# First full adaLN attention and int8 feed-forward kernel in raw Bass, with hand-placed semaphores across a setup block and a per-batch block

A Trainium2 kernel in raw Bass, reviewed for correctness before it was run.

## The reference

~~~python
import numpy as np
import jax
import jax.numpy as jnp
def _softmax(x, axis=-1):
    return jax.nn.softmax(x, axis=axis)
def _gelu(x):
    return jax.nn.gelu(x, approximate=True)
def _silu(x):
    return jax.nn.silu(x)
def _sigmoid(x):
    return jax.nn.sigmoid(x)
def _layernorm(x, axis=-1, eps=1e-05):
    m = jnp.mean(x, axis=axis, keepdims=True)
    v = jnp.var(x, axis=axis, keepdims=True)
    return (x - m) / jnp.sqrt(v + eps)
def _scatter_add(tgt, idx, src, axis=0):
    return tgt.at[idx].add(src)
def _segment_sum(src, seg, n):
    return jax.ops.segment_sum(src, seg, n)
kernel_name = 'mk_adaln_ffn_d1_seqx_r2_cee904'
def setup_inputs(seed: int=0):
    np.random.seed(seed)
    _w = jnp.asarray
    def _rec_inputs():
        import jax
        import jax.numpy as jnp
        _rk = jax.random.key(seed)
        x = -0.0002928 + 1 * jax.random.normal(jax.random.fold_in(_rk, 1), (16, 512, 512), jnp.float32)
        _lenS = 512 - jax.random.randint(jax.random.fold_in(_rk, 7), (16,), 0, max(1, 512 // 4) + 1, jnp.int32)
        _lenS2 = 512 - jax.random.randint(jax.random.fold_in(_rk, 8), (16,), 0, max(1, 512 // 4) + 1, jnp.int32)
        cond_256 = -0.106481 + 1.03144 * jax.random.normal(jax.random.fold_in(_rk, 12), (16, 128), jnp.float32)
        _validS = jnp.arange(512)[None, :] < _lenS[:, None]
        _validS2 = jnp.arange(512)[None, :] < _lenS2[:, None]
        _causal = jnp.tril(jnp.ones((512, 512), dtype=bool))
        mask_SxS_bk1 = jnp.broadcast_to(_validS[0:1, :], (512, 512))
        return (x, cond_256, mask_SxS_bk1)
    x, cond_256, mask_SxS_bk1 = _rec_inputs()
    def _L0_cond_setup():
        import jax, jax.numpy as jnp
        import numpy as np
        EPS = 1e-06
        key = jax.random.key(seed)
        ks = jax.random.split(key, 8)
        B, S, E, C = (2, 1024, 512, 128)
        x = jax.random.normal(ks[0], (B, S, E), dtype=jnp.float32)
        mask = jnp.triu(jnp.ones((S, S), dtype=bool), k=1)
        conditioning = jax.random.normal(ks[1], (B, C), dtype=jnp.float32)
        sc = 1.0 / np.sqrt(E)
        Wq = jax.random.normal(ks[2], (E, E), dtype=jnp.float32) * sc
        Wk = jax.random.normal(ks[3], (E, E), dtype=jnp.float32) * sc
        Wv = jax.random.normal(ks[4], (E, E), dtype=jnp.float32) * sc
        Wo = jax.random.normal(ks[5], (E, E), dtype=jnp.float32) * sc
        rms_scale = jnp.ones((E,), dtype=jnp.float32)
        Wc = jax.random.normal(ks[6], (2 * E, C), dtype=jnp.float32) * 0.02
        bc = jax.random.normal(ks[7], (2 * E,), dtype=jnp.float32) * 0.02
        return {'x': x, 'mask': mask, 'conditioning': conditioning, 'Wq': Wq, 'Wk': Wk, 'Wv': Wv, 'Wo': Wo, 'rms_scale': rms_scale, 'Wc': Wc, 'bc': bc}
    _L0_cond_all = _L0_cond_setup()
    _L0_cond_in = {k: v for k, v in _L0_cond_all.items() if k in ('Wq', 'Wk', 'Wv', 'Wo', 'rms_scale', 'Wc', 'bc')}
    del _L0_cond_all
    def _L0_ffn_setup():
        import jax, jax.numpy as jnp
        import numpy as np
        INT8_MAX = 127.0
        def _absmax_scale(x, axes):
            amax = jnp.max(jnp.abs(x), axis=axes, keepdims=True)
            return jnp.maximum(amax, 1e-12) / INT8_MAX
        key = jax.random.key(seed)
        k1, k2 = jax.random.split(key)
        lhs = jax.random.normal(k1, (4, 4096, 512), dtype=jnp.float32)
        rhs = jax.random.normal(k2, (512, 512), dtype=jnp.float32)
        return {'lhs': lhs, 'rhs': rhs}
    _L0_ffn_all = _L0_ffn_setup()
    _L0_ffn_in = {k: v for k, v in _L0_ffn_all.items() if k in ('rhs',)}
    del _L0_ffn_all
    return {'x': x, 'cond_256': cond_256, 'mask_SxS_bk1': mask_SxS_bk1, 'L0_cond_Wq': _L0_cond_in['Wq'], 'L0_cond_Wk': _L0_cond_in['Wk'], 'L0_cond_Wv': _L0_cond_in['Wv'], 'L0_cond_Wo': _L0_cond_in['Wo'], 'L0_cond_rms_scale': _L0_cond_in['rms_scale'], 'L0_cond_Wc': _L0_cond_in['Wc'], 'L0_cond_bc': _L0_cond_in['bc'], 'L0_ffn_rhs': _L0_ffn_in['rhs']}
def reference(x, cond_256, mask_SxS_bk1, L0_cond_Wq, L0_cond_Wk, L0_cond_Wv, L0_cond_Wo, L0_cond_rms_scale, L0_cond_Wc, L0_cond_bc, L0_ffn_rhs):
    import jax
    import jax.numpy as jnp
    def _L0_cond_ref(x, mask, conditioning, Wq, Wk, Wv, Wo, rms_scale, Wc, bc):
        import jax, jax.numpy as jnp
        import numpy as np
        EPS = 1e-06
        B, S, E = x.shape
        H = 16
        D = E // H
        scale = D ** (-0.5)
        def proj(W):
            return (x @ W.T).reshape(B, S, H, D).transpose(0, 2, 1, 3)
        q, k, v = (proj(Wq), proj(Wk), proj(Wv))
        scores = jnp.einsum('bhsd,bhtd->bhst', q, k) * scale
        scores = jnp.where(mask[None, None, :, :], -jnp.inf, scores)
        attn = jax.nn.softmax(scores, axis=-1)
        out = jnp.einsum('bhst,bhtd->bhsd', attn, v)
        out = out.transpose(0, 2, 1, 3).reshape(B, S, E)
        out = out @ Wo.T
        rms = jnp.sqrt(jnp.mean(out * out, axis=-1, keepdims=True) + EPS)
        xn = out / rms * rms_scale
        mod = jax.nn.silu(conditioning) @ Wc.T + bc
        shift, sc = jnp.split(mod, 2, axis=-1)
        xn = xn * (1.0 + sc[:, None, :]) + shift[:, None, :]
        return xn
    def _L0_ffn_ref(lhs, rhs):
        import jax, jax.numpy as jnp
        import numpy as np
        INT8_MAX = 127.0
        def _absmax_scale(x, axes):
            amax = jnp.max(jnp.abs(x), axis=axes, keepdims=True)
            return jnp.maximum(amax, 1e-12) / INT8_MAX
        lhs_scale = _absmax_scale(lhs, (2,))
        rhs_scale = _absmax_scale(rhs, (0,))
        q_lhs = jnp.clip(jnp.round(lhs / lhs_scale), -INT8_MAX, INT8_MAX).astype(jnp.int8)
        q_rhs = jnp.clip(jnp.round(rhs / rhs_scale), -INT8_MAX, INT8_MAX).astype(jnp.int8)
        acc = jax.lax.dot_general(q_lhs, q_rhs, (((2,), (0,)), ((), ())), preferred_element_type=jnp.int32)
        return acc.astype(jnp.float32) * lhs_scale * rhs_scale
    x = x + _L0_ffn_ref(_L0_cond_ref(x, mask_SxS_bk1, cond_256, L0_cond_Wq, L0_cond_Wk, L0_cond_Wv, L0_cond_Wo, L0_cond_rms_scale, L0_cond_Wc, L0_cond_bc), L0_ffn_rhs)
    return x
_drawn_inputs = setup_inputs
def setup_inputs(seed=0):
    import zlib
    import numpy as np
    out = dict(_drawn_inputs(seed))
    spreads = {'L0_cond_rms_scale': (1.0, 0.2)}
    factors = {}
    for name, (base, spread) in spreads.items():
        noise = np.random.default_rng([zlib.crc32(name.encode()), seed]).standard_normal(out[name].shape)
        drawn = base * np.exp(spread * noise) if base else spread * noise
        out[name] = jnp.asarray(drawn.astype(out[name].dtype))
    for name, factor in factors.items():
        out[name] = (out[name] * factor).astype(out[name].dtype)
    return out
~~~

## The kernel

A first version; none has passed the check yet.

The setup block transposes the four projection weights, splits them into float32r high and low parts, quantises `rhs` per column, and writes the conditioning gain and shift rows to DRAM. The second block loops over the sixteen batches on every engine. It computes Q, K and V with three-product float32r matmuls, then software-pipelines sixty-four head and row-tile units through scores, masked softmax, transpose and value product. The tail of each batch applies the output projection, RMS norm, modulation, int8 quantisation, the bf16 integer matmul, dequantisation and the residual add.

~~~python
import concourse.bass as bass
from concourse import mybir
from contextlib import ExitStack
def adaln_ffn_kernel(nc, x, cond, mask, wq, wk, wv, wo, rms_scale, wc, bc, rhs, out):
    f32, f32r, bf16 = mybir.dt.float32, mybir.dt.float32r, mybir.dt.bfloat16
    u8, i32 = mybir.dt.uint8, mybir.dt.int32
    ALU, ACT, AX = mybir.AluOpType, mybir.ActivationFunctionType, mybir.AxisListType
    P = 128
    B, S, E = x.shape
    C = cond.shape[1]
    H = 16
    D = E // H
    ST, KC = S // P, E // P
    HG = P // D
    SCALE = float(D) ** -0.5
    EPS, TINY, QMAX = 1e-6, 1e-12, 127.0
    NEG = -1e30
    FLOOR = -1e29
    ROUND = 12582912.0
    mod_rows = nc.dram_tensor("mod_rows", [B, 1, 2 * E], f32, kind="Internal").ap()
    ctx = ExitStack()
    with ctx:
        def sb(name, shape, dt, scope=ctx):
            return scope.enter_context(nc.sbuf_tensor(name, shape, dt))
        def sem(name):
            return ctx.enter_context(nc.semaphore(name))
        def need(eng, s, value):
            if not isinstance(value, int) or value > 0:
                eng.wait_ge(s, value)
        bank = [ctx.enter_context(nc.psum_tensor(f"bank{i}", [P, 512], f32)) for i in range(8)]
        WT = sb("WT", [P, 4, 2, KC, E], f32r)
        WQ, WK, WV, WO = range(4)
        rhs_q = sb("rhs_q", [P, KC, E], bf16)
        rhs_scale = sb("rhs_scale", [P, E], f32)
        ident = sb("ident", [P, P], f32)
        ident_b = sb("ident_b", [P, P], bf16)
        rounder = sb("rounder", [P, 1], f32)
        minus_half = sb("minus_half", [P, 1], f32)
        mask8 = sb("mask8", [P, ST, S], u8)
        gain_shift = sb("gain_shift", [P, 2 * E], f32)
        sq_junk = sb("sq_junk", [P, E], bf16)
        ssq = sb("ssq", [P, 2], f32)
        meansq = sb("meansq", [P, 2], f32)
        rinv = sb("rinv", [P, 2], f32)
        xm = sb("xm", [P, 2, E], f32)
        amax = sb("amax", [P, 2], f32)
        row_scale = sb("row_scale", [P, 2], f32)
        row_inv = sb("row_inv", [P, 2], f32)
        yr = sb("yr", [P, E], f32)
        q = sb("q", [P, 2, E], bf16)
        qT = sb("qT", [P, 2, KC, P], bf16)
        xres = sb("xres", [P, 2, E], f32)
        O_hi = sb("O_hi", [P, KC, S], f32r)
        O_lo = sb("O_lo", [P, KC, S], f32r)
        t_wo, t_sq, t_v, t_rinv, t_xm, t_xn = (sem(f"t_{n}") for n in ("wo", "sq", "v", "rinv", "xm", "xn"))
        t_am, t_ls, t_rs, t_y, t_q, t_qtr, t_qT, t_ff, t_z, t_o = (
            sem(f"t_{n}") for n in ("am", "ls", "rs", "y", "q", "qtr", "qT", "ff", "z", "o"))
        t_gs = sem("t_gs")
        t_xr = [sem("t_xr0"), sem("t_xr1")]
        t_st = [sem("t_st0"), sem("t_st1")]
        def hi(m, k):
            return WT[:, m, 0, k, :]
        def lo(m, k):
            return WT[:, m, 1, k, :]
        def product3(pe, out_ap, lhs_hi, lhs_lo, rhs_hi, rhs_lo, chunks):
            for c in range(chunks):
                pe.matmul(out_ap, lhs_hi(c), rhs_hi(c), start=(c == 0), stop=False)
                pe.matmul(out_ap, lhs_hi(c), rhs_lo(c), start=False, stop=False)
                last = pe.matmul(out_ap, lhs_lo(c), rhs_hi(c), start=False, stop=(c == chunks - 1))
            return last
        def tail_wo(pe, b, t, psum):
            last = product3(nc.tensor, psum[:, :], lambda c: O_hi[:, c, t * P:(t + 1) * P],
                            lambda c: O_lo[:, c, t * P:(t + 1) * P],
                            lambda c: hi(WO, c), lambda c: lo(WO, c), KC)
            last.then_inc(t_wo, 1)
        def tail_square(act, b, t, psum):
            act.wait_ge(t_wo, b * ST + t + 1)
            nc.scalar.activation(sq_junk[:, :], psum[:, :], ACT.Square,
                                 accum_out=ssq[:, t % 2:t % 2 + 1]).then_inc(t_sq, 1)
        def tail_rinv(pool, b, t):
            s = slice(t % 2, t % 2 + 1)
            pool.wait_ge(t_sq, b * ST + t + 1)
            nc.gpsimd.tensor_scalar(meansq[:, s], ssq[:, s], 1.0 / E, EPS, ALU.mult, ALU.add).then_inc(t_v, 1)
            pool.wait_ge(t_v, b * ST + t + 1)
            nc.gpsimd.tensor_tensor(rinv[:, s], meansq[:, s], minus_half[:, :], ALU.pow).then_inc(t_rinv, 1)
        def tail_gain(dve, b, t, psum, batches_before):
            s = slice(t % 2, t % 2 + 1)
            dve.wait_ge(t_rinv, b * ST + t + 1)
            if t == 0:
                dve.wait_ge(t_gs, b * 16 + 16)
            need(dve, t_st[t % 2], b * 32 + 16 * (t // 2))
            nc.vector.scalar_tensor_tensor(xm[:, t % 2, :], psum[:, :], rinv[:, s], gain_shift[:, 0:E],
                                           ALU.mult, ALU.mult).then_inc(t_xm, 1)
        def tail_shift(pool, b, t):
            pool.wait_ge(t_xm, b * ST + t + 1)
            nc.gpsimd.tensor_tensor(xm[:, t % 2, :], xm[:, t % 2, :], gain_shift[:, E:2 * E],
                                    ALU.add).then_inc(t_xn, 1)
        def tail_scales(dve, b, t):
            s = slice(t % 2, t % 2 + 1)
            n = b * ST + t + 1
            dve.wait_ge(t_xn, n)
            nc.vector.tensor_reduce(amax[:, s], xm[:, t % 2, :], AX.X, ALU.max,
                                    apply_absolute_value=True).then_inc(t_am, 1)
            dve.wait_ge(t_am, n)
            nc.vector.tensor_scalar(row_scale[:, s], amax[:, s], TINY, 1.0 / QMAX,
                                    ALU.max, ALU.mult).then_inc(t_ls, 1)
            dve.wait_ge(t_ls, n)
            nc.vector.reciprocal(row_inv[:, s], row_scale[:, s]).then_inc(t_rs, 1)
        def tail_round(act, b, t):
            s = slice(t % 2, t % 2 + 1)
            act.wait_ge(t_rs, b * ST + t + 1)
            need(act, t_q, b * ST + t)
            nc.scalar.activation(yr[:, :], xm[:, t % 2, :], ACT.Identity, bias=rounder[:, :],
                                 scale=row_inv[:, s]).then_inc(t_y, 1)
        def tail_quant(dve, b, t):
            dve.wait_ge(t_y, b * ST + t + 1)
            need(dve, t_qtr, b * ST + t - 1)
            nc.vector.tensor_scalar(q[:, t % 2, :], yr[:, :], ROUND, None, ALU.subtract).then_inc(t_q, 1)
        def tail_q_transpose(pe, b, t, psum):
            pe.wait_ge(t_q, b * ST + t + 1)
            pb = psum[:, 0:E // 2].bitcast(bf16)
            for c in range(KC):
                last = nc.tensor.transpose(pb[:, c * P:(c + 1) * P], q[:, t % 2, c * P:(c + 1) * P], ident_b[:, :])
            last.then_inc(t_qtr, 1)
        def tail_q_copy(dve, b, t, psum):
            dve.wait_ge(t_qtr, b * ST + t + 1)
            need(dve, t_ff, b * ST + t - 1)
            pb = psum[:, 0:E // 2].bitcast(bf16)
            nc.vector.tensor_copy(qT[:, t % 2, :, :].rearrange("p c s -> p (c s)"), pb).then_inc(t_qT, 1)
        def tail_ffn(pe, b, t, psum):
            pe.wait_ge(t_qT, b * ST + t + 1)
            for c in range(KC):
                last = nc.tensor.matmul(psum[:, :], qT[:, t % 2, c, :], rhs_q[:, c, :],
                                        start=(c == 0), stop=(c == KC - 1))
            last.then_inc(t_ff, 1)
        def tail_dequant(dve, b, t, psum):
            dve.wait_ge(t_ff, b * ST + t + 1)
            nc.vector.scalar_tensor_tensor(xm[:, t % 2, :], psum[:, :], row_scale[:, t % 2:t % 2 + 1],
                                           rhs_scale[:, :], ALU.mult, ALU.mult).then_inc(t_z, 1)
        def tail_residual(pool, b, t):
            pool.wait_ge(t_z, b * ST + t + 1)
            pool.wait_ge(t_xr[t % 2], b * 32 + 16 * (t // 2) + 16)
            nc.gpsimd.tensor_tensor(xm[:, t % 2, :], xm[:, t % 2, :], xres[:, t % 2, :],
                                    ALU.add).then_inc(t_o, 1)
        def tail_load_residual(sp, b, t):
            src = x[b, t * P:(t + 1) * P, :]
            need(sp, t_o, b * ST + t - 1)
            sp.dma_start(xres[:, t % 2, :], src).then_inc(t_xr[t % 2], 16)
        def tail_store(sp, b, t):
            dst = out[b, t * P:(t + 1) * P, :]
            sp.wait_ge(t_o, b * ST + t + 1)
            sp.dma_start(dst, xm[:, t % 2, :]).then_inc(t_st[t % 2], 16)
        def tail_load_gains(sp, b):
            src = mod_rows[b].partition_broadcast(P)
            need(sp, t_xn, b * ST)
            sp.dma_start(gain_shift[:, :], src).then_inc(t_gs, 16)
        w_in = [sem(f"w_in{i}") for i in range(5)]
        w_tr, w_hi, w_lo = sem("w_tr"), sem("w_hi"), sem("w_lo")
        small_in, mask_in, mod_out = sem("small_in"), sem("mask_in"), sem("mod_out")
        const_ready, half_ready = sem("const_ready"), sem("half_ready")
        r_am, r_ls, r_inv, r_y, r_q, r_qtr, r_done = (sem(f"r_{n}") for n in ("am", "ls", "inv", "y", "q", "qtr", "done"))
        r_diag, r_bc, r_scale = sem("r_diag"), sem("r_bc"), sem("r_scale")
        c_exp, c_chain, c_tr, c_cp = sem("c_exp"), sem("c_chain"), sem("c_tr"), sem("c_cp")
        c_wtr, c_wcp, c_mm, c_mod = sem("c_wtr"), sem("c_wcp"), sem("c_mm"), sem("c_mod")
        m_bf, m_cnt, m_chain, flag_ready = sem("m_bf"), sem("m_cnt"), sem("m_chain"), sem("flag_ready")
        setup_done = sem("setup_done")
        flag = sb("flag", [1, 1], i32)
        valid = sb("valid", [P, 1], f32)
        gather = sb("gather", [P, P], f32)
        valid_sel = sb("valid_sel", [P, KC, D], f32)
        scope = ExitStack()
        stage = sb("stage", [P, 2, KC, E], f32, scope)
        wcs = sb("wcs", [P, 2 * KC, C], f32, scope)
        wcT = sb("wcT", [P, 2 * E], f32, scope)
        cond_s = sb("cond_s", [B, C], f32, scope)
        cond_e = sb("cond_e", [B, C], f32, scope)
        condT = sb("condT", [P, B], f32, scope)
        bc_s = sb("bc_s", [B, 2 * E], f32, scope)
        rms_s = sb("rms_s", [B, E], f32, scope)
        mod_s = sb("mod_s", [B, 2 * E], f32, scope)
        mask_b = sb("mask_b", [P, ST, S], bf16, scope)
        ones_b = sb("ones_b", [P, P], bf16, scope)
        ones_f = sb("ones_f", [P, P], f32, scope)
        r_amax = sb("r_amax", [P, KC], f32, scope)
        r_lscale = sb("r_lscale", [P, KC], f32, scope)
        r_linv = sb("r_linv", [P, KC], f32, scope)
        r_yr = sb("r_yr", [P, KC, E], f32, scope)
        r_qn = sb("r_qn", [P, KC, E], bf16, scope)
        r_dg = sb("r_dg", [P, KC, P], f32, scope)
        left = sb("left", [P, S], f32, scope)
        prod = sb("prod", [P, P], f32, scope)
        sums = sb("sums", [P, 8], f32, scope)
        sel0 = sb("sel0", [P, KC, D], f32, scope)
        weights = [wq, wk, wv, wo, rhs]
        with nc.Block() as block:
            @block.sync
            def _(sp):
                def natural(w):
                    return w.rearrange("(c p) n -> p c n", p=P)
                sp.dma_start(stage[:, 0, :, :], natural(wq)).then_inc(w_in[0], 16)
                sp.dma_start(stage[:, 1, :, :], natural(wk)).then_inc(w_in[1], 16)
                sp.dma_start(mask8[:, :, :], natural(mask)).then_inc(mask_in, 16)
                sp.dma_start(cond_s[:, :], cond).then_inc(small_in, 16)
                sp.dma_start(wcs[:, :, :], natural(wc)).then_inc(small_in, 16)
                sp.dma_start(bc_s[:, :], bc.rearrange("(o n) -> o n", o=1).partition_broadcast(B)).then_inc(small_in, 16)
                sp.dma_start(rms_s[:, :], rms_scale.rearrange("(o n) -> o n", o=1).partition_broadcast(B)).then_inc(small_in, 16)
                for i in range(2, 5):
                    sp.wait_ge(w_tr, 4 * (i - 1))
                    sp.dma_start(stage[:, i % 2, :, :], natural(weights[i])).then_inc(w_in[i], 16)
                sp.wait_ge(c_mod, 3)
                sp.dma_start(mod_rows.rearrange("b o n -> (b o) n"), mod_s[:, :]).then_inc(mod_out, 16)
                sp.wait_ge(mod_out, 16)
            @block.gpsimd
            def _(pool):
                for m in (ident, ident_b):
                    nc.gpsimd.memset(m[:, :], 0.0).then_inc(half_ready, 1)
                pool.wait_ge(half_ready, 2)
                for m in (ident, ident_b):
                    nc.gpsimd.affine_select(out=m[:, :], in_=m[:, :], compare_op=ALU.not_equal, fill=1.0,
                                            base=0, pattern=[[-1, P]], channel_multiplier=1).then_inc(const_ready, 1)
            @block.vector
            def _(dve):
                chain = [0]
                def linked(s, ins):
                    chain[0] += 1
                    ins.then_inc(s, 1)
                    dve.wait_ge(s, chain[0])
                nc.vector.memset(rounder[:, :], ROUND)
                nc.vector.memset(minus_half[:, :], -0.5)
                nc.vector.memset(ones_f[:, :], 1.0)
                nc.vector.memset(ones_b[:, :], 1.0).then_inc(const_ready, 1)
                nc.vector.memset(sel0[:, :, :], 0.0).then_inc(c_chain, 1)
                dve.wait_ge(c_chain, 1)
                for g in range(KC):
                    nc.vector.memset(sel0[:, g, g:g + 1], 1.0)
                nc.vector.memset(sel0[:, 0, KC:D], 1.0).then_inc(c_chain, 1)
                dve.wait_ge(mask_in, 16)
                nc.vector.tensor_copy(mask_b[:, :, :], mask8[:, :, :]).then_inc(m_bf, 1)
                dve.wait_ge(c_exp, 1)
                linked(m_chain, nc.vector.tensor_scalar_add(cond_e[:, :], cond_e[:, :], 1.0))
                linked(m_chain, nc.vector.reciprocal(cond_e[:, :], cond_e[:, :]))
                nc.vector.tensor_tensor(cond_s[:, :], cond_s[:, :], cond_e[:, :], ALU.mult).then_inc(c_cp, 1)
                dve.wait_ge(c_tr, 1)
                nc.vector.tensor_copy(condT[:, :], bank[4][:, 0:B]).then_inc(c_cp, 1)
                for h in range(2):
                    dve.wait_ge(c_wtr, h + 1)
                    nc.vector.tensor_copy(wcT[:, h * E:(h + 1) * E], bank[5 + h][:, :]).then_inc(c_wcp, 1)
                dve.wait_ge(c_mm, 2)
                nc.vector.tensor_tensor(mod_s[:, E:2 * E], bank[5][0:B, :], bc_s[:, 0:E], ALU.add).then_inc(c_mod, 1)
                nc.vector.tensor_tensor(mod_s[:, 0:E], bank[6][0:B, :], bc_s[:, E:2 * E], ALU.add).then_inc(c_mod, 1)
                dve.wait_ge(c_mod, 2)
                nc.vector.scalar_tensor_tensor(mod_s[:, 0:E], mod_s[:, 0:E], 1.0, rms_s[:, :],
                                               ALU.add, ALU.mult).then_inc(c_mod, 1)
                dve.wait_ge(m_cnt, 1)
                last_keys = slice(S - P, S)
                linked(m_chain, nc.vector.tensor_scalar(left[:, :], bank[7][:, :], -1.0, float(S), ALU.mult, ALU.add))
                linked(m_chain, nc.vector.tensor_tensor(prod[:, :], bank[7][:, last_keys], left[:, last_keys], ALU.mult))
                nc.vector.reduce_sum(sums[:, 0:1], left[:, 0:S - P], AX.X)
                nc.vector.reduce_sum(sums[:, 2:3], left[:, last_keys], AX.X)
                linked(m_chain, nc.vector.reduce_sum(sums[:, 1:2], prod[:, :], AX.X))
                nc.vector.tensor_tensor(flag[:, :], sums[0:1, 0:1], sums[0:1, 1:2], ALU.add).then_inc(flag_ready, 1)
                linked(m_chain, nc.vector.tensor_scalar(sums[:, 3:4], sums[:, 2:3], float(S), None, ALU.max))
                linked(m_chain, nc.vector.reciprocal(sums[:, 4:5], sums[:, 3:4]))
                linked(m_chain, nc.vector.tensor_scalar(valid[:, :], bank[4][:, 32:33], -1.0 / S, 1.0, ALU.mult, ALU.add))
                linked(m_chain, nc.vector.scalar_tensor_tensor(prod[:, :], bank[7][:, last_keys], sums[:, 4:5],
                                                               ident[:, :], ALU.mult, ALU.add))
                nc.vector.tensor_scalar(gather[:, :], prod[:, :], valid[:, :], None, ALU.mult)
                dve.wait_ge(c_chain, 2)
                nc.vector.tensor_scalar(valid_sel[:, :, :], sel0[:, :, :], valid[:, :], None, ALU.mult)
                for m in range(4):
                    for k in range(KC):
                        u = 4 * m + k
                        dve.wait_ge(w_hi, u + 1)
                        nc.vector.tensor_tensor(lo(m, k), bank[u % 4][:, :], hi(m, k).bitcast(f32),
                                                ALU.subtract).then_inc(w_lo, 1)
                for c in range(KC):
                    dve.wait_ge(w_tr, 17 + c)
                    nc.vector.tensor_reduce(r_amax[:, c:c + 1], bank[c][:, :], AX.X, ALU.max,
                                            apply_absolute_value=True).then_inc(r_am, 1)
                dve.wait_ge(r_am, KC)
                nc.vector.tensor_scalar(r_lscale[:, :], r_amax[:, :], TINY, 1.0 / QMAX, ALU.max, ALU.mult).then_inc(r_ls, 1)
                dve.wait_ge(r_ls, 1)
                nc.vector.reciprocal(r_linv[:, :], r_lscale[:, :]).then_inc(r_inv, 1)
                for c in range(KC):
                    last = nc.vector.tensor_scalar(r_dg[:, c, :], ident[:, :], r_lscale[:, c:c + 1], None, ALU.mult)
                last.then_inc(r_diag, 1)
                for c in range(KC):
                    dve.wait_ge(r_y, c + 1)
                    nc.vector.tensor_scalar(r_qn[:, c, :], r_yr[:, c, :], ROUND, None, ALU.subtract).then_inc(r_q, 1)
                dve.wait_ge(r_bc, 1)
                nc.vector.tensor_copy(rhs_scale[:, :], bank[4][:, :]).then_inc(r_scale, 1)
                for k in range(KC):
                    dve.wait_ge(r_qtr, k + 1)
                    last = nc.vector.tensor_copy(rhs_q[:, k, :], bank[k][:, 0:E // 2].bitcast(bf16))
                last.then_inc(setup_done, 1)
            @block.scalar
            def _(act):
                act.wait_ge(small_in, 64)
                nc.scalar.activation(cond_e[:, :], cond_s[:, :], ACT.Exp, scale=-1.0).then_inc(c_exp, 1)
                for m in range(4):
                    for k in range(KC):
                        u = 4 * m + k
                        act.wait_ge(w_tr, u + 1)
                        nc.scalar.activation(hi(m, k), bank[u % 4][:, :], ACT.Copy).then_inc(w_hi, 1)
                act.wait_ge(r_inv, 1)
                act.wait_ge(const_ready, 3)
                for c in range(KC):
                    nc.scalar.activation(r_yr[:, c, :], bank[c][:, :], ACT.Identity, bias=rounder[:, :],
                                         scale=r_linv[:, c:c + 1]).then_inc(r_y, 1)
            @block.tensor
            def _(pe):
                pe.wait_ge(const_ready, 3)
                pe.wait_ge(m_bf, 1)
                for s in range(ST):
                    nc.tensor.matmul(bank[7][:, :], ones_b[:, :], mask_b[:, s, :], start=(s == 0), stop=(s == ST - 1))
                for s in range(ST):
                    last = nc.tensor.matmul(bank[4][:, 32:33], mask_b[:, s, S - P:S], ones_b[:, 0:1],
                                            start=(s == 0), stop=(s == ST - 1))
                last.then_inc(m_cnt, 1)
                pe.wait_ge(c_cp, 1)
                nc.tensor.transpose(bank[4][:, 0:B], cond_s[:, :], ident[0:B, 0:B]).then_inc(c_tr, 1)
                for h in range(2):
                    for c in range(KC):
                        last = nc.tensor.transpose(bank[5 + h][:, c * P:(c + 1) * P], wcs[:, h * KC + c, :], ident[:, :])
                    last.then_inc(c_wtr, 1)
                pe.wait_ge(c_cp, 2)
                pe.wait_ge(c_wcp, 2)
                for h in range(2):
                    nc.tensor.matmul(bank[5 + h][0:B, :], condT[:, :], wcT[:, h * E:(h + 1) * E],
                                     start=True, stop=True).then_inc(c_mm, 1)
                for m in range(5):
                    pe.wait_ge(w_in[m], 16)
                    for k in range(KC):
                        u = 4 * m + k
                        if u >= 4:
                            pe.wait_ge(w_lo, u - 3)
                        for c in range(KC):
                            last = nc.tensor.transpose(bank[u % 4][:, c * P:(c + 1) * P],
                                                       stage[:, m % 2, c, k * P:(k + 1) * P], ident[:, :])
                        last.then_inc(w_tr, 1)
                pe.wait_ge(r_diag, 1)
                pe.wait_ge(flag_ready, 1)
                pe.wait_ge(m_chain, 9)
                nc.tensor.matmul(bank[4][:, :], ones_f[:, :], r_dg[:, :, :].rearrange("p c n -> p (c n)"),
                                 start=True, stop=True).then_inc(r_bc, 1)
                pe.wait_ge(r_q, KC)
                for k in range(KC):
                    pb = bank[k][:, 0:E // 2].bitcast(bf16)
                    for c in range(KC):
                        last = nc.tensor.transpose(pb[:, c * P:(c + 1) * P], r_qn[:, c, k * P:(k + 1) * P], ident_b[:, :])
                    last.then_inc(r_qtr, 1)
        scope.close()
        def general_path():
            g_x, g_go, g_mask, g_mb = sem("g_x"), sem("g_go"), sem("g_mask"), sem("g_mb")
            g_xtr, g_xhi, g_xlo = sem("g_xtr"), sem("g_xhi"), sem("g_xlo")
            g_qk, g_qkc = sem("g_qk"), sem("g_qkc")
            g_s, g_sm, g_mx, g_nb, g_e, g_rl, g_pn, g_tr, g_pt, g_pv, g_ohi, g_olo = (
                sem(f"g_{n}") for n in ("s", "sm", "mx", "nb", "e", "rl", "pn", "tr", "pt", "pv", "ohi", "olo"))
            gs = ExitStack()
            xs = sb("g_xs", [P, ST, E], f32, gs)
            xT = [sb(f"g_xT{i}", [P, KC, S], f32r, gs) for i in range(2)]
            qk = sb("g_qkT", [P, 2, KC, S], f32, gs)
            v = sb("g_v", [P, ST, E], f32, gs)
            bias = sb("g_bias", [P, ST, S], f32, gs)
            sm = sb("g_sm", [P, 2, S], f32, gs)
            pr = sb("g_pr", [P, 2, S], f32, gs)
            pT = sb("g_pT", [P, 2, S], f32, gs)
            st4 = sb("g_st4", [P, 2, 4], f32, gs)
            UNITS = H * ST
            units = [(n // (HG * ST), n // ST % HG, n % ST) for n in range(UNITS)]
            def sync(sp):
                with sp.Fori(0, B) as b:
                    src = x[b].rearrange("(t p) e -> p t e", p=P)
                    one = b + 1
                    sp.wait_ge(g_go, one)
                    sp.dma_start(xs[:, :, :], src).then_inc(g_x, 16)
                    src = mod_rows[b].partition_broadcast(P)
                    sp.dma_start(gain_shift[:, :], src).then_inc(t_gs, 16)
                    for t in range(ST):
                        src = x[b, t * P:(t + 1) * P, :]
                        if t >= 2:
                            before = b * ST + t - 1
                            sp.wait_ge(t_o, before)
                        sp.dma_start(xres[:, t % 2, :], src).then_inc(t_xr[t % 2], 16)
                        if t >= 1:
                            tail_store(sp, b, t - 1)
                    tail_store(sp, b, ST - 1)
                for s in range(2):
                    sp.wait_ge(t_st[s], 16 * B * ST // 2)
            def gpsimd(pool):
                with pool.Fori(0, B) as b:
                    for t in range(ST):
                        tail_rinv(pool, b, t)
                        tail_shift(pool, b, t)
                        tail_residual(pool, b, t)
            def scalar(act):
                with act.Fori(0, B) as b:
                    for k in range(KC):
                        act.wait_ge(g_xtr, b * KC + k + 1)
                        nc.scalar.activation(xT[0][:, k, :], bank[k % 2][:, :], ACT.Copy).then_inc(g_xhi, 1)
                    for u in range(3 * KC):
                        act.wait_ge(g_qk, b * 3 * KC + u + 1)
                        dst = qk[:, u // KC, u % KC, :] if u < 2 * KC else v[:, u % KC, :]
                        nc.scalar.activation(dst, bank[u % 2][:, :], ACT.Copy).then_inc(g_qkc, 1)
                    for i in range(UNITS + 1):
                        if i < UNITS:
                            s = i % 2
                            act.wait_ge(g_nb, b * UNITS + i + 1)
                            if i >= 2:
                                act.wait_ge(g_tr, b * UNITS + i - 1)
                            nc.scalar.activation(pr[:, s, :], sm[:, s, :], ACT.Exp, bias=st4[:, s, 1:2],
                                                 scale=SCALE, accum_out=st4[:, s, 2:3]).then_inc(g_e, 1)
                        if i >= 1:
                            n = i - 1
                            act.wait_ge(g_tr, b * UNITS + n + 1)
                            if n >= 2:
                                act.wait_ge(g_pv, b * UNITS + n - 1)
                            nc.scalar.activation(pT[:, n % 2, :], bank[2 + n % 2][:, :], ACT.Copy).then_inc(g_pt, 1)
                            if n % (HG * ST) == HG * ST - 1:
                                g = n // (HG * ST)
                                act.wait_ge(g_pv, b * UNITS + n + 1)
                                nc.scalar.activation(O_hi[:, g, :], bank[4 + g % 2][:, :], ACT.Copy).then_inc(g_ohi, 1)
                    for t in range(ST):
                        tail_square(act, b, t, bank[6])
                        tail_round(act, b, t)
            def vector(dve):
                for s in range(ST):
                    last = nc.vector.tensor_scalar(bias[:, s, :], mask8[:, s, :], NEG, None, ALU.mult)
                last.then_inc(g_mb, 1)
                dve.wait_ge(g_mb, 1)
                nc.vector.memset(st4[:, :, :], 0.0).then_inc(g_go, 1)
                with dve.Fori(0, B) as b:
                    for k in range(KC):
                        dve.wait_ge(g_xhi, b * KC + k + 1)
                        nc.vector.tensor_tensor(xT[1][:, k, :], bank[k % 2][:, :], xT[0][:, k, :].bitcast(f32),
                                                ALU.subtract).then_inc(g_xlo, 1)
                    for i in range(UNITS + 1):
                        if i < UNITS:
                            s = i % 2
                            dve.wait_ge(g_s, b * UNITS + i + 1)
                            if i >= 2:
                                dve.wait_ge(g_e, b * UNITS + i - 1)
                            nc.vector.tensor_tensor(sm[:, s, :], bank[s][:, :], bias[:, units[i][2], :],
                                                    ALU.add).then_inc(g_sm, 1)
                            dve.wait_ge(g_sm, b * UNITS + i + 1)
                            nc.vector.reduce_max(st4[:, s, 0:1], sm[:, s, :], AX.X).then_inc(g_mx, 1)
                            dve.wait_ge(g_mx, b * UNITS + i + 1)
                            nc.vector.tensor_scalar(st4[:, s, 1:2], st4[:, s, 0:1], FLOOR, -SCALE,
                                                    ALU.max, ALU.mult).then_inc(g_nb, 1)
                        if i >= 1:
                            s = (i - 1) % 2
                            dve.wait_ge(g_e, b * UNITS + i)
                            nc.vector.reciprocal(st4[:, s, 3:4], st4[:, s, 2:3]).then_inc(g_rl, 1)
                            dve.wait_ge(g_rl, b * UNITS + i)
                            nc.vector.tensor_scalar(pr[:, s, :], pr[:, s, :], st4[:, s, 3:4], None,
                                                    ALU.mult).then_inc(g_pn, 1)
                            if i % (HG * ST) == 0:
                                g = i // (HG * ST) - 1
                                dve.wait_ge(g_ohi, b * KC + g + 1)
                                nc.vector.tensor_tensor(O_lo[:, g, :], bank[4 + g % 2][:, :],
                                                        O_hi[:, g, :].bitcast(f32), ALU.subtract).then_inc(g_olo, 1)
                    for t in range(ST):
                        tail_gain(dve, b, t, bank[6], 0) if t >= 2 else general_gain(dve, b, t)
                        tail_scales(dve, b, t)
                        dve.wait_ge(t_y, b * ST + t + 1)
                        nc.vector.tensor_scalar(q[:, t % 2, :], yr[:, :], ROUND, None, ALU.subtract).then_inc(t_q, 1)
                        dve.wait_ge(t_qtr, b * ST + t + 1)
                        nc.vector.tensor_copy(qT[:, t % 2, :, :].rearrange("p c s -> p (c s)"),
                                              bank[7][:, 0:E // 2].bitcast(bf16)).then_inc(t_qT, 1)
                        tail_dequant(dve, b, t, bank[4])
                    dve.wait_ge(t_o, b * ST + ST)
                    for s in range(2):
                        dve.wait_ge(t_st[s], b * 32 + 32)
                    nc.vector.memset(st4[:, :, 0:1], 0.0).then_inc(g_go, 1)
            def general_gain(dve, b, t):
                s = slice(t % 2, t % 2 + 1)
                dve.wait_ge(t_rinv, b * ST + t + 1)
                dve.wait_ge(t_gs, b * 16 + 16)
                nc.vector.scalar_tensor_tensor(xm[:, t % 2, :], bank[6][:, :], rinv[:, s], gain_shift[:, 0:E],
                                               ALU.mult, ALU.mult).then_inc(t_xm, 1)
            def tensor(pe):
                def transpose_weights(b, n):
                    s = n % 2
                    pe.wait_ge(g_pn, b * UNITS + n + 1)
                    if n >= 2:
                        pe.wait_ge(g_pt, b * UNITS + n - 1)
                    for c in range(ST):
                        last = nc.tensor.transpose(bank[2 + s][:, c * P:(c + 1) * P], pr[:, s, c * P:(c + 1) * P],
                                                   ident[:, :])
                    last.then_inc(g_tr, 1)
                def weigh_values(b, n):
                    g, r, t = units[n]
                    pe.wait_ge(g_pt, b * UNITS + n + 1)
                    if n % (HG * ST) == 0 and g >= 2:
                        pe.wait_ge(g_olo, b * KC + g - 1)
                    for c in range(ST):
                        last = nc.tensor.matmul(bank[4 + g % 2][r * D:(r + 1) * D, t * P:(t + 1) * P],
                                                v[:, c, (HG * g + r) * D:(HG * g + r + 1) * D],
                                                pT[:, n % 2, c * P:(c + 1) * P], start=(c == 0), stop=(c == ST - 1))
                    last.then_inc(g_pv, 1)
                with pe.Fori(0, B) as b:
                    pe.wait_ge(g_x, b * 16 + 16)
                    for k in range(KC):
                        if k >= 2:
                            pe.wait_ge(g_xlo, b * KC + k - 1)
                        for t in range(ST):
                            last = nc.tensor.transpose(bank[k % 2][:, t * P:(t + 1) * P],
                                                       xs[:, t, k * P:(k + 1) * P], ident[:, :])
                        last.then_inc(g_xtr, 1)
                    pe.wait_ge(g_xlo, b * KC + KC)
                    for u in range(3 * KC):
                        if u >= 2:
                            pe.wait_ge(g_qkc, b * 3 * KC + u - 1)
                        m, c0 = (WQ, WK, WV)[u // KC], (u % KC) * P
                        if m != WV:
                            last = product3(nc.tensor, bank[u % 2][:, :], lambda k: WT[:, m, 0, k, c0:c0 + P],
                                            lambda k: WT[:, m, 1, k, c0:c0 + P],
                                            lambda k: xT[0][:, k, :], lambda k: xT[1][:, k, :], KC)
                        else:
                            last = product3(nc.tensor, bank[u % 2][:, :], lambda k: xT[0][:, k, c0:c0 + P],
                                            lambda k: xT[1][:, k, c0:c0 + P], lambda k: hi(m, k), lambda k: lo(m, k), KC)
                        last.then_inc(g_qk, 1)
                    pe.wait_ge(g_qkc, b * 3 * KC + 3 * KC)
                    for i in range(UNITS + 2):
                        if i < UNITS:
                            g, r, t = units[i]
                            if i >= 2:
                                pe.wait_ge(g_sm, b * UNITS + i - 1)
                            nc.tensor.matmul(bank[i % 2][:, :], qk[r * D:(r + 1) * D, 0, g, t * P:(t + 1) * P],
                                             qk[r * D:(r + 1) * D, 1, g, :], start=True, stop=True).then_inc(g_s, 1)
                        if 1 <= i <= UNITS:
                            transpose_weights(b, i - 1)
                        if i >= 2:
                            weigh_values(b, i - 2)
                    pe.wait_ge(g_olo, b * KC + KC)
                    for t in range(ST):
                        if t:
                            pe.wait_ge(t_xm, b * ST + t)
                        tail_wo(pe, b, t, bank[6])
                        tail_q_transpose(pe, b, t, bank[7])
                        if t:
                            pe.wait_ge(t_z, b * ST + t)
                        tail_ffn(pe, b, t, bank[4])
            return gs, sync, gpsimd, scalar, vector, tensor
        gscope, g_sync, g_pool, g_act, g_dve, g_pe = general_path()
        with gscope, nc.Block() as block:
            block.sync(g_sync)
            block.gpsimd(g_pool)
            block.scalar(g_act)
            block.vector(g_dve)
            block.tensor(g_pe)
_INS = ['x', 'cond_256', 'mask_SxS_bk1', 'L0_cond_Wq', 'L0_cond_Wk', 'L0_cond_Wv', 'L0_cond_Wo',
        'L0_cond_rms_scale', 'L0_cond_Wc', 'L0_cond_bc', 'L0_ffn_rhs']
_OUTS = [((16, 512, 512), 'float32')]
def kernel(**inputs):
    import numpy as _np
    import concourse.bacc as _bacc
    from concourse import mybir as _mybir
    from concourse.bass_utils import run_bass_kernel_spmd as _run
    nc = _bacc.Bacc("TRN2", target_bir_lowering=False, num_devices=1)
    arrays, args = {}, []
    for name in _INS:
        a = _np.ascontiguousarray(inputs[name])
        arrays[f"in_{name}_dram"] = a
        args.append(nc.dram_tensor(f"in_{name}_dram", a.shape, _mybir.dt.from_np(a.dtype), kind="ExternalInput").ap())
    for i, (shape, dtype) in enumerate(_OUTS):
        dt = _mybir.dt.from_np(_np.dtype(dtype))
        args.append(nc.dram_tensor(f"out_{i}_dram", shape, dt, kind="ExternalOutput").ap())
    adaln_ffn_kernel(nc, *args)
    r = _run(nc, [arrays], core_ids=[0])
    got = tuple(r.results[0][f"out_{i}_dram"] for i in range(len(_OUTS)))
    return got[0]
~~~

## The check

The check is the build for the chip, then a run in the instruction-level simulator with its race detector on. The run must end, and the outputs must be finite and agree with the reference within bounds. The ways it can end:

A. it passes
B. a data race: two accesses to the same memory (SBUF, PSUM or DRAM) that nothing orders, a PSUM bank conflict among them
C. a semaphore race: a wait that different increments can meet, or an increment or clear that is not ordered with a wait and can change what the wait sees
D. deadlock or hang: instructions wait on each other for ever, whether the build finds the cycle, the simulator stops, or the run times out
E. NaN or inf turns up in an output or on the way
F. wrong values: finite, but they differ from the reference by more than the check allows
G. a read of memory that was never written or still holds another tile's data, or an access out of bounds
H. the build refuses the kernel: no space, an operand or instruction that the hardware rules do not allow, or a check of the builder such as low-precision accumulation
I. the chip stops the program with an error

## The review, before the run

**Riskiest place: the hand-over of a head group inside the 64-unit pipeline.** `HG = 4` and `ST = 4`, so a group is 16 units. Three engines meet at its end. The trace below takes batch 0, group 0, whose last unit is n = 15.

- DVE at i = 16 forms `sm` for unit 16 and normalises unit 15, which brings `g_pn` to 16. Since `i % (HG * ST) == 0`, it then runs `dve.wait_ge(g_ohi, b * KC + g + 1)`, that is `g_ohi >= 1`. Unit 16 is normalised only at DVE i = 17.
- ACT at i = 16 runs exp for unit 16 and copies `pT` for n = 15. It then runs `act.wait_ge(g_pv, b * UNITS + n + 1)`, that is `g_pv >= 16`, before it copies `O_hi` and increments `g_ohi`.
- PE reaches `weigh_values(b, 15)`, the sixteenth `g_pv` increment, at i = 17. In that same trip `transpose_weights(b, 16)` comes first. It waits `pe.wait_ge(g_pn, b * UNITS + n + 1)`, that is `g_pn >= 17`.

DVE therefore waits for ACT, ACT for PE, and PE for the seventeenth `g_pn`, which DVE issues only after its own wait. No other instruction increments `g_pn`, `g_ohi` or `g_pv`. Score 17 is already issued and exp 16 is done, so neither frees anything. The cycle closes in the first batch. The last group would escape, because PE at i = 65 has no transpose ahead of `weigh_values(63)`, but group 0 never completes. Taking `O_lo` at least one DVE trip later, or weighing values before the next transpose, would break the cycle.

**Checked in the rest of the pipeline.**
- Score banks 0 and 1: PE waits for `g_sm` of unit i-2, so reuse is ordered.
- `sm` and `st4` column 1 are protected by `g_e`. `pr` is protected by `g_tr`, `pT` by `g_pv`, and banks 2 and 3 by `g_pt`.
- Value banks 4 and 5: groups 2 and 3 wait for `g_olo` of group g-2. Accumulation groups within a quadrant run one after another, so `start` clears no open group.
- QKV: unit u waits `g_qkc >= u-1`, matching two banks. The layouts agree: q and k are feature-major, v is key-major.

**Setup block.**
- `const_ready` totals 3 and `small_in` totals 64; both waits need every increment.
- Weight banks: `w_lo >= u-3` frees bank u%4, and `w_lo` follows `w_hi`, so ACT and DVE never share a bank.
- Stage slots: `w_tr >= 4*(i-1)` is the last transpose of the weight that held the slot.
- `m_chain` counts exactly nine linked instructions, matching PE's wait of 9 before bank 4 is rewritten.
- DVE reads `ident` without its own wait, but `m_cnt` comes from PE after `const_ready`, so the read is ordered.
- `mod_rows` is complete before the next block because SP waits `mod_out`.

**Tail of each batch.**
- `xres` reuse waits `t_o`, and `xm` reuse waits `t_st[t%2] >= b*32+16` for t = 2 and 3. Slots 0 and 1 of the next batch are covered by the DVE waits before `g_go`.
- `t_xr` and `t_st` gain 32 per batch per slot, matching the waits and the final 512.
- Bank 6 is held by `t_xm`, bank 7 by `t_qT`, and bank 4 by `t_z` and `g_olo`.

**Numerics.** Adding 12582912 gives round-to-nearest-even, and bf16 holds integers up to 127 exactly. Multiplying by a reciprocal can flip a rare rounding by one step. The mask bias of -1e30 gives zero after exp, with the row maximum taken after masking.

**Space.** SBUF peaks below about 180 KiB per partition, and about 80 semaphores are used.

**Remaining doubts.** Whether the builder accepts `ALU.pow` on GpSimd, operands starting at partition 96, and float32r outputs cannot be settled from the code. Any refusal would come before the simulator runs.

Chances: A 2%, B 3%, C 1%, D 86%, E 1%, F 1%, G 1%, H 4%, I 1%.

Forecast: D

## The result

The version deadlocked.

~~~text
DeadlockException: Deadlock detected!
simulate(): machine quiescent with 10 timeline(s) still parked — deadlock:
  core 0 I-1392: parked on SemWait { wait: SyncWait { sync_type: semaphore, id: 176, ant_name: Some("g_ohi"), wait_mode: sem_ge_reg, wait_value: None, wait_reg: Some("DVE_tmp_1158") }, receive_overhead_ns: 7 }
  core 0 I-1394: parked on DeviceAcquire { device: Engine { engine: DVE, component: WAIT_STAGE }, role: OTHER, parts: DeviceParts { mask: 65535, mode: 0 } }
  core 0 I-2550: parked on SemWait { wait: SyncWait { sync_type: semaphore, id: 172, ant_name: Some("g_pn"), wait_mode: sem_ge_reg, wait_value: None, wait_reg: Some("PE_tmp_2547") }, receive_overhead_ns: 12 }
  core 0 I-3393: parked on DeviceAcquire { device: Engine { engine: Pool, component: WAIT_STAGE }, role: OTHER, parts: DeviceParts { mask: 65535, mode: 0 } }
  core 0 I-436: parked on SemWait { wait: SyncWait { sync_type: semaphore, id: 115, ant_name: Some("t_o"), wait_mode: sem_ge_reg, wait_value: None, wait_reg: Some("SP_tmp_433") }, receive_overhead_ns: 0 }
  core 0 I-477: parked on SemWait { wait: SyncWait { sync_type: semaphore, id: 101, ant_name: Some("t_sq"), wait_mode: sem_ge_reg, wait_value: None, wait_reg: Some("Pool_tmp_474") }, receive_overhead_ns: 35 }
  core 0 I-479: parked on DeviceAcquire { device: Engine { engine: Pool, component: WAIT_STAGE }, role: OTHER, parts: DeviceParts { mask: 65535, mode: 0 } }
  core 0 I-481: parked on DeviceAcquire { device: Engine { engine: Pool, component: WAIT_STAGE }, role: OTHER, parts: DeviceParts { mask: 65535, mode: 0 } }
  core 0 I-735: parked on SemWait { wait: SyncWait { sync_type: semaphore, id: 175, ant_name: Some("g_pv"), wait_mode: sem_ge_reg, wait_value: None, wait_reg: Some("Activation_tmp_718") }, receive_overhead_ns: 8 }
  core 0 I-737: parked on DeviceAcquire { device: Engine { engine: Activation, component: WAIT_STAGE }, role: OTHER, parts: DeviceParts { mask: 65535, mode: 0 } }
  Core 0: DVE waits for ACT, ACT waits for PE, PE waits for DVE.
  The program has branches, so an instruction said to be still to come may never run.
  Core 0: DVE is stuck at I-1392 (TensorTensor, kernel.py:460): g_ohi (Sem176) is 0 and must be >= 1. ACT I-735 (Activation, kernel.py:422) would add 1, but ACT is stuck at it; 3 more instructions would add to it.
  Core 0: ACT is stuck at I-735 (Activation, kernel.py:422): g_pv (Sem175) is 15 and must be >= 16. PE I-2334 (Matmult, kernel.py:497) adds 1 on each pass of its loop, and PE is stuck in that loop at I-2550; 63 more instructions would add to it.
[cut]
~~~

## The repair

A later version passed the same check. Against the failing version:

~~~diff
--- before.py
+++ after.py
@@ -79,10 +79,12 @@
                                  accum_out=ssq[:, t % 2:t % 2 + 1]).then_inc(t_sq, 1)
         def tail_rinv(pool, b, t):
             s = slice(t % 2, t % 2 + 1)
-            pool.wait_ge(t_sq, b * ST + t + 1)
-            nc.gpsimd.tensor_scalar(meansq[:, s], ssq[:, s], 1.0 / E, EPS, ALU.mult, ALU.add).then_inc(t_v, 1)
             pool.wait_ge(t_v, b * ST + t + 1)
             nc.gpsimd.tensor_tensor(rinv[:, s], meansq[:, s], minus_half[:, :], ALU.pow).then_inc(t_rinv, 1)
+        def tail_meansq(dve, b, t):
+            s = slice(t % 2, t % 2 + 1)
+            dve.wait_ge(t_sq, b * ST + t + 1)
+            nc.vector.tensor_scalar(meansq[:, s], ssq[:, s], 1.0 / E, EPS, ALU.mult, ALU.add).then_inc(t_v, 1)
         def tail_gain(dve, b, t, psum, batches_before):
             s = slice(t % 2, t % 2 + 1)
             dve.wait_ge(t_rinv, b * ST + t + 1)
@@ -402,7 +404,7 @@
                         act.wait_ge(g_qk, b * 3 * KC + u + 1)
                         dst = qk[:, u // KC, u % KC, :] if u < 2 * KC else v[:, u % KC, :]
                         nc.scalar.activation(dst, bank[u % 2][:, :], ACT.Copy).then_inc(g_qkc, 1)
-                    for i in range(UNITS + 1):
+                    for i in range(UNITS + 3):
                         if i < UNITS:
                             s = i % 2
                             act.wait_ge(g_nb, b * UNITS + i + 1)
@@ -410,16 +412,16 @@
                                 act.wait_ge(g_tr, b * UNITS + i - 1)
                             nc.scalar.activation(pr[:, s, :], sm[:, s, :], ACT.Exp, bias=st4[:, s, 1:2],
                                                  scale=SCALE, accum_out=st4[:, s, 2:3]).then_inc(g_e, 1)
-                        if i >= 1:
+                        if 1 <= i <= UNITS:
                             n = i - 1
                             act.wait_ge(g_tr, b * UNITS + n + 1)
                             if n >= 2:
                                 act.wait_ge(g_pv, b * UNITS + n - 1)
                             nc.scalar.activation(pT[:, n % 2, :], bank[2 + n % 2][:, :], ACT.Copy).then_inc(g_pt, 1)
-                            if n % (HG * ST) == HG * ST - 1:
-                                g = n // (HG * ST)
-                                act.wait_ge(g_pv, b * UNITS + n + 1)
-                                nc.scalar.activation(O_hi[:, g, :], bank[4 + g % 2][:, :], ACT.Copy).then_inc(g_ohi, 1)
+                        if i >= HG * ST and i % (HG * ST) == 2:
+                            g = i // (HG * ST) - 1
+                            act.wait_ge(g_pv, b * UNITS + i - 2)
+                            nc.scalar.activation(O_hi[:, g, :], bank[4 + g % 2][:, :], ACT.Copy).then_inc(g_ohi, 1)
                     for t in range(ST):
                         tail_square(act, b, t, bank[6])
                         tail_round(act, b, t)
@@ -434,7 +436,7 @@
                         dve.wait_ge(g_xhi, b * KC + k + 1)
                         nc.vector.tensor_tensor(xT[1][:, k, :], bank[k % 2][:, :], xT[0][:, k, :].bitcast(f32),
                                                 ALU.subtract).then_inc(g_xlo, 1)
-                    for i in range(UNITS + 1):
+                    for i in range(UNITS + 3):
                         if i < UNITS:
                             s = i % 2
                             dve.wait_ge(g_s, b * UNITS + i + 1)
@@ -447,19 +449,20 @@
                             dve.wait_ge(g_mx, b * UNITS + i + 1)
                             nc.vector.tensor_scalar(st4[:, s, 1:2], st4[:, s, 0:1], FLOOR, -SCALE,
                                                     ALU.max, ALU.mult).then_inc(g_nb, 1)
-                        if i >= 1:
+                        if 1 <= i <= UNITS:
                             s = (i - 1) % 2
                             dve.wait_ge(g_e, b * UNITS + i)
                             nc.vector.reciprocal(st4[:, s, 3:4], st4[:, s, 2:3]).then_inc(g_rl, 1)
                             dve.wait_ge(g_rl, b * UNITS + i)
                             nc.vector.tensor_scalar(pr[:, s, :], pr[:, s, :], st4[:, s, 3:4], None,
                                                     ALU.mult).then_inc(g_pn, 1)
-                            if i % (HG * ST) == 0:
-                                g = i // (HG * ST) - 1
-                                dve.wait_ge(g_ohi, b * KC + g + 1)
-                                nc.vector.tensor_tensor(O_lo[:, g, :], bank[4 + g % 2][:, :],
-                                                        O_hi[:, g, :].bitcast(f32), ALU.subtract).then_inc(g_olo, 1)
+                        if i >= HG * ST and i % (HG * ST) == 2:
+                            g = i // (HG * ST) - 1
+                            dve.wait_ge(g_ohi, b * KC + g + 1)
+                            nc.vector.tensor_tensor(O_lo[:, g, :], bank[4 + g % 2][:, :],
+                                                    O_hi[:, g, :].bitcast(f32), ALU.subtract).then_inc(g_olo, 1)
                     for t in range(ST):
+                        tail_meansq(dve, b, t)
                         tail_gain(dve, b, t, bank[6], 0) if t >= 2 else general_gain(dve, b, t)
                         tail_scales(dve, b, t)
                         dve.wait_ge(t_y, b * ST + t + 1)
~~~

## Which parts matter

Each of these was run through the same check:

- the repair without its part at lines 419 to 422 (from `if n % (HG * ST) == HG * ST - 1:`) of the failing version: passed the check
- only the part of the repair at lines 82 to 86 (from `pool.wait_ge(t_sq, b * ST + t + 1)`) of the failing version: deadlocked, as before
- only the part of the repair at lines 405 to 405 (from `for i in range(UNITS + 1):`) of the failing version: deadlocked, as before
- only the part of the repair at lines 413 to 413 (from `if i >= 1:`) of the failing version: deadlocked, as before
- only the part of the repair at lines 419 to 422 (from `if n % (HG * ST) == HG * ST - 1:`) of the failing version: deadlocked, as before
- only the part of the repair at lines 437 to 437 (from `for i in range(UNITS + 1):`) of the failing version: deadlocked, as before

## Why

The fault is the order of three waits at the end of a group of `HG * ST` = 16 units that another group of the batch follows. Batch 0, group 0 is counted below; its last unit is n = 15.

**DVE, trip i = 16, in code order.**
- It forms `sm` for unit 16 and brings `g_nb` to 17.
- It normalises unit 15, which brings `g_pn` to 16.
- `if i % (HG * ST) == 0:` holds, so it runs `dve.wait_ge(g_ohi, b * KC + g + 1)`, which needs 1.
- The seventeenth `g_pn` increment stands later, in trip i = 17.

**ACT, trip i = 16, in code order.**
- It runs the exp of unit 16, then copies `pT` for n = 15.
- It runs `act.wait_ge(g_pv, b * UNITS + n + 1)`, which needs 16.
- The `O_hi` copy that increments `g_ohi` stands after that wait.

**PE, trip i = 17, in code order.**
- It issues score 17.
- `transpose_weights(b, 16)` waits for `g_pn >= 17`.
- Only then comes `weigh_values(b, 15)`, the sixteenth `g_pv` increment.

So DVE waits for ACT, ACT for PE, and PE for DVE. The tool reports `g_ohi (Sem176) is 0 and must be >= 1` and `g_pv (Sem175) is 15 and must be >= 16`, with PE parked on `g_pn`. The needed `g_pn` value is not printed; the 17 comes from the code. The Pool wait on `t_sq` and the SP wait on `t_o` belong to the tail, which no engine can feed yet, so they are consequences.

**What removes it.** DVE now takes `O_lo` under `if i >= HG * ST and i % (HG * ST) == 2:`, at i = 18, 34, 50 and 66. By then it has issued `g_pn` 17 and 18, so PE passes the transpose of unit 16, weighs unit 15 and releases ACT. This cures the cycle: no hand-over is dropped. The reuse of banks 4 and 5 is still held by `g_olo`.

Two neighbouring DVE edits belong with the move.
- `range(UNITS + 3)` lets trip 66 happen. With the old bound the last group would get no `O_lo`, and PE's `g_olo` wait of `b * KC + KC` would stay open.
- `if 1 <= i <= UNITS:` keeps the extra trips from waiting on a sixty-fifth `g_e` in the same batch.

These two consequences are read from the code. No run isolates the moved DVE block, and none applies the three DVE edits alone.

**What is not needed.** The repair without the ACT change at lines 419 to 422 passed. There ACT still copies `O_hi` at i = 16, and its two extra trips do nothing, so ACT behaves as in the failing version. The ACT change alone deadlocked: DVE still waits at i = 16, never issues `g_nb` 18, and ACT stops at i = 17 before reaching its moved copy. The ACT range and guard edits and the DVE range edit each deadlocked alone as well.

**What is unrelated.** Moving the mean square from Pool to DVE (`tail_meansq`) touches none of the three semaphores in the cycle, and lines 82 to 86 alone deadlocked. Whether the rest of the repair would pass without it is not run, so the evidence does not say what it is for.

A delay of one trip on DVE with ACT's copy left at i = 16, or weighing values before the next transpose on PE, would also break the cycle by the code; both are not run. One trip on DVE would not suffice with ACT's copy moved to i = 18: DVE would then wait at i = 17 before issuing `g_nb` 19, which ACT needs at the start of trip 18.

## On a chip

Yes, it would hang on a chip in the first batch, because the three in-order instruction streams wait on increments that stand behind each other's waits whatever the timing. This rests on the code's wait order and on the Trainium skill's "Debugging Trainium Hangs", which lists an unsatisfiable set of semaphore waits among the causes of a kernel hang. No chip run is shown.

## The review in hindsight

The review was right in cause and letter. The deciding step was to write out a whole trip of each engine at the group boundary instead of matching each wait with the existence of its increment. It placed `transpose_weights(b, 16)` ahead of `weigh_values(b, 15)` in PE's trip 17, and the seventeenth `g_pn` behind DVE's `g_ohi` wait.

The tool's values, `g_ohi` at 0 and `g_pv` at 15, match the trace. The review's proposal to take `O_lo` at least one DVE trip later is the direction the repair took, with two trips, and the run that kept ACT's copy in its old place shows that moving that copy is not needed; that the DVE move is the part that matters is read from the code. Its alternative of weighing values before the next transpose is not run.

Its open doubt about `ALU.pow` on GpSimd is answered by the passing version, which still uses it.

## What to carry to other kernels

In a software pipeline spread over several engines, trace the trips at a group boundary as well as the steady state, and list each engine's waits and increments in code order. When an engine blocks on the result of unit n, check that it has already issued everything the other engines need in order to finish unit n, including work for unit n+1 that stands ahead of it in their order. When a step is moved to a later trip, extend the loop bound so the last group still reaches it, limit the other steps to their own trips, and recheck the waits that guard the buffers the step reads and the waits of other engines on its result.
